# A change to a kernel

A Trainium2 kernel in raw Bass. Each change is traced through the code before it is run; then its result is given, and at the end why.

## The inputs

From the reference program:

~~~python
kernel_name = 'mk_decoder_preln_d2_seqx_r8_5e5c4a'
~~~

The reference program's inputs, by name, type and shape:

~~~text
x: float32 [4, 256, 256]
ctx_512: float32 [4, 256, 64]
L0_attn_q_w: float32 [2048, 256]
L0_attn_q_b: float32 [2048]
L0_attn_k_w: float32 [2048, 256]
L0_attn_k_b: float32 [2048]
L0_attn_v_w: float32 [2048, 256]
L0_attn_v_b: float32 [2048]
L0_attn_a_w: float32 [16, 256]
L0_attn_a_b: float32 [16]
L0_attn_b_w: float32 [16, 256]
L0_attn_b_b: float32 [16]
L0_attn_og_w: float32 [2048, 256]
L0_attn_o_w: float32 [256, 2048]
L0_attn_o_b: float32 [256]
L0_xattn_W_k: float32 [64, 64]
L0_xattn_b_k: float32 [64]
L0_xattn_ln_gamma: float32 [256]
L0_xattn_ln_beta: float32 [256]
L0_ffn_U: float32 [8, 256, 64]
L0_ffn_V: float32 [8, 64, 256]
L0_ffn_W1: float32 [256, 256]
L0_ffn_b1: float32 [256]
L0_ffn_W2: float32 [256, 8]
L0_ffn_b2: float32 [8]
L1_attn_Wqkv_w: float32 [768, 256]
L1_attn_Wqkv_b: float32 [768]
L1_attn_out_w: float32 [256, 256]
L1_attn_out_b: float32 [256]
L1_xattn_Wq: float32 [2048, 256]
L1_xattn_w_kc_q: float32 [16, 128, 192]
L1_xattn_w_kc_kv: float32 [16, 128, 64]
L1_xattn_W_qr: float32 [16, 192, 64]
L1_xattn_W_kr: float32 [16, 64, 64]
L1_xattn_Wo: float32 [256, 2048]
L1_ffn_w_gate: float32 [256, 8]
L1_ffn_w_gate_up: float32 [8, 256, 256]
L1_ffn_w_down: float32 [8, 128, 256]
L1_ffn_w_sh_gate_up: float32 [256, 1024]
L1_ffn_w_sh_down: float32 [512, 256]
~~~

## The kernel

This version passes the check below. Parts that the changes do not touch are left out, as marked.

~~~python
from contextlib import ExitStack, contextmanager
import concourse.bass as bass
from concourse import mybir
F32 = mybir.dt.float32
F32R = mybir.dt.float32r
ALU = mybir.AluOpType
ACT = mybir.ActivationFunctionType
AX_X = mybir.AxisListType.X
ds = bass.ds
P = 128
B, S, D = 4, 256, 256
T = B * S
NT = T // P
KT = D // P
# ... lines 15 to 25 left out
PAIRS = H1 // 2
ALL = PAIRS * B
OUT_AT = 5
BEHIND = 3
RING = 8
# ... lines 31 to 34 left out
CHUNKS = 2 * HP2
STEPS = 2 * CHUNKS
NQ = 32
BLOCKS = Q2 // NQ
TILES = 2 * Q2 // P
# ... lines 40 to 42 left out
E6, I6, SH6 = 8, 128, 512
SF = SH6 // P
UNITS = E6 + SF
# ... lines 46 to 61 left out
def ln_before(s, b):
    return B + WOVEN.index((s, b)) if s in (1, 2, 3) else B * s + b
class Chain:
    def __init__(self, eng, sem):
        self.eng, self.sem, self.n, self.loop = eng, sem, 0, None
    def value(self):
        if self.loop is None:
            return self.n
        i, first, start, per = self.loop
# ... lines 71 to 114 left out
        "a_w": tiles(g["L1_attn_Wqkv_w"].T),
# ... lines 116 to 158 left out
def decoder(nc, a, out):
    with ExitStack() as kept:
        def sb(name, shape, dt=F32):
            return kept.enter_context(nc.sbuf_tensor(name, shape, dt))
        def passing(stack, name, shape, dt=F32):
            return stack.enter_context(nc.sbuf_tensor(name, shape, dt))
        def sem(name):
            return kept.enter_context(nc.semaphore(name))
        bank = [kept.enter_context(nc.psum_tensor(f"bank{n}", [P, 512], F32)) for n in range(8)]
        X = sb("X", [P, NT, D])
        HN = sb("HN", [P, NT, D])
        HT = sb("HT", [P, KT, T])
# ... lines 171 to 179 left out
        with ExitStack() as at_end:
            passing(at_end, "big_first_half", [P, 8192])
            down_hi, down_lo = [passing(at_end, n, [P, E6, D], F32R) for n in ("down_hi", "down_lo")]
# ... lines 183 to 189 left out
        work = sb("work", [P, 9216])
        with ExitStack() as late:
            passing(late, "o_w_first_half", [P, H0 // 2, D])
            lat_hi, lat_lo = passing(late, "lat_hi", [P, T], F32R), passing(late, "lat_lo", [P, T], F32R)
        o_w = sb("o_w", [P, H0, D])
        with ExitStack() as late:
            x_lo = passing(late, "x_lo", [P, KT, T], F32R)
# ... lines 197 to 237 left out
        latT = sb("latT", [P, T])
# ... lines 239 to 270 left out
        wq = big[:, 12288:12288 + H2 * D].rearrange("p (h i) -> p h i", h=H2)
        wkc = work[:, 5376:5376 + H2 * Q2].rearrange("p (h q) -> p h q", h=H2)
        A = big[:, 0:HP2 * KT * 2 * Q2].rearrange("p (m k c) -> p m k c", m=HP2, k=KT)
        a_b = sb("a_b", [P, 6])
        a_bs = sb("a_bs", [P, 6])
        a_par = sb("a_par", [P, 2])
        aob_row = sb("aob_row", [P, D])
        a_q = work[:, 0:1024].rearrange("p (j m t) -> p j m t", j=2, m=KT)
        a_k = [work[:, 1024:2048].rearrange("p (o m t) -> p o m t", o=2, m=KT),
               o_w[:, H0 // 2:H0 // 2 + 4, :].rearrange("p (o m) t -> p o m t", o=2)]
        a_vT = work[:, 2048:2560].rearrange("p (m t) -> p m t", m=KT)
# ... lines 282 to 284 left out
        a_p = work[:, 4672:4672 + RING * TB * S].rearrange("p (n t s) -> p n t s", n=RING, t=TB)
        a_cT = HN[:, TB:2 * TB, :]
        a_pT = big[:, 8192:12288].rearrange("p (n l t) -> p n l t", n=8, l=TB)
        a_nm = sb("a_nm", [P, RING, TB])
        a_sum = sb("a_sum", [P, RING, TB])
        a_rc = sb("a_rc", [P, RING, TB])
        AS = [b[:, :].rearrange("p (t s) -> p t s", t=TB) for b in (bank[2], bank[3], bank[0], bank[6])]
# ... lines 292 to 297 stand in the diff
        l_rot = work[:, 3072:4608].rearrange("p (o t) -> p o t", o=TILES)
        l_p = work[:, 4608:6656].rearrange("p (n t l) -> p n t l", n=4, t=TB)
        l_pT = work[:, 6656:8704].rearrange("p (n j l t) -> p n j l t", n=2, j=2, l=TB)
        l_cT = big[:, 8192:16384].rearrange("p (m t) -> p m t", m=HP2)
# ... lines 302 to 304 left out
        LQ = bank[0:2]
# ... lines 306 to 311 left out
        e_gate = sb("e_gate", [P, KT, E6])
        e_rev = sb("e_rev", [P, E6])
        e_gu = big[:, 0:4096].rearrange("p (k e f) -> p k e f", k=KT, e=E6)
        e_sgu = big[:, 4096:6144].rearrange("p (k f) -> p k f", k=KT)
        e_dn = big[:, 6144:8192].rearrange("p (e d) -> p e d", e=E6)
        e_r = work[:, 8704:8704 + 6 * NT * E6].rearrange("p (n t e) -> p n t e", n=6, t=NT)
# ... lines 318 to 325 left out
        EL = bank[2][:, 0:NT * E6].rearrange("p (t e) -> p t e", t=NT)
        with ExitStack() as early:
            H_hi, H_lo = passing(early, "H_hi", [P, KT, T], F32R), passing(early, "H_lo", [P, KT, T], F32R)
            W_hi, W_lo = [passing(early, n, [P, 2, KT, 4 * D0], F32R) for n in ("W_hi", "W_lo")]
        with ExitStack() as last:
            E_hi = passing(last, "E_hi", [P, KT, T], F32R)
            passing(last, "Gw_end", [P, 1024])
            US_hi = passing(last, "US_hi", [P, KT, 2, SH6], F32R)
        Gw = sb("Gw", [P, HP2, TILES, P])
        with ExitStack() as mid:
            f_wvu = passing(mid, "f_wvu", [P, 2048])
            gam_row = passing(mid, "gam_row", [P, S])
            bet_row = passing(mid, "bet_row", [P, S])
            f_w1 = passing(mid, "f_w1", [P, KT, D])
            f_sel = passing(mid, "f_sel", [FK, FM, P])
            a_ow = passing(mid, "a_ow", [P, KT, D])
            a_w = passing(mid, "a_w", [P, KT, 3 * D])
        f_v = f_wvu[:, 0:1024].rearrange("p (k c) -> p k c", k=KT)
# ... lines 344 to 349 stand in the diff
        shared_hi = sb("shared_hi", [P, SF, D], F32R)
        def unit_part(u, of_experts, of_shared):
            if u < SF:
                return of_shared[:, :, :, u * P:u * P + P]
            return of_experts[:, :, u - SF]
        def unit_weights(u):
            if u < SF:
# ... lines 357 to 363 stand in the diff
        ld_w = sem("ld_w")
        ld_first = [sem(f"ld_first{n}") for n in range(2)]
        ld_b = [sem(f"ld_b{j}") for j in range(2)]
        h_hi = sem("h_hi")
# ... lines 368 to 375 left out
        ln_h = sem("ln_h")
        ln_tr = sem("ln_tr")
        ln_ht = sem("ln_ht")
# ... lines 379 to 411 left out
        ld_6 = sem("ld_6")
# ... lines 413 to 442 left out
        fo_read = sem("fo_read")
# ... lines 444 to 455 left out
        at_od = sem("at_od")
        as_rc = sem("as_rc")
        ap_ok = sem("ap_ok")
        ac_mm = sem("ac_mm")
# ... lines 460 to 464 left out
        xl_ok = sem("xl_ok")
        ah_ok = sem("ah_ok")
        al_ok = sem("al_ok")
        lb_mm = sem("lb_mm")
        lb_rot = sem("lb_rot")
        lb_add = sem("lb_add")
        lat_r = sem("lat_r")
# ... lines 472 to 494 left out
        eg_ok = sem("eg_ok")
# ... lines 496 to 499 left out
        d_hi = sem("d_hi")
        d_lo = sem("d_lo")
# ... lines 502 to 509 left out
        def _(sp):
# ... lines 511 to 520 left out
            for dst, src in ((ctxT, "ctxT"), (wk_T[:, :], "wk_T"), (bk_col[:, :], "bk")):
                sp.dma_start(dst, a[src]).then_inc(ld_cx, 16)
# ... lines 523 to 534 left out
            for dst, src in ((ctx_tok, "ctx"), (cos_k, "cos_k"), (sin_k, "sin_k")):
                sp.dma_start(dst, a[src]).then_inc(ld_k, 16)
            sp.wait_ge(pj_mm, NT * H0)
            for dst, src in ((gam_row, "gam"), (bet_row, "bet")):
                sp.dma_start(dst[:, :], a[src].partition_broadcast(P)).then_inc(ld_2, 16)
            for dst, src in ((f_w1[:], "f_w1"), (f_b1[:], "f_b1"), (f_w2[:], "f_w2"), (f_sel[:], "f_sel"), (f_v, "f_v"), (f_u, "f_u")):
                sp.dma_start(dst, a[src]).then_inc(ld_3, 16)
            sp.dma_start(f_b2[:, :], a["f_b2"].partition_broadcast(P)).then_inc(ld_3, 16)
            for dst, src in ((a_w, "a_w"), (a_b, "a_b"), (a_par, "a_par"), (a_ow, "a_ow"), (e_gate, "e_gate")):
                sp.dma_start(dst[:], a[src]).then_inc(ld_4, 16)
            for dst, src in ((aob_row, "aob"), (e_rev, "e_rev")):
                sp.dma_start(dst[:, :], a[src].partition_broadcast(P)).then_inc(ld_4, 16)
# ... lines 547 to 550 left out
            for dst, src in ((qr_T, "qr_T"), (kr_T, "kr_T")):
                sp.dma_start(dst, a[src]).then_inc(ld_g, 16)
            sp.dma_start(wq, a["wq"]).then_inc(ld_a, 16)
            for dst, src in ((kc_kv, "kc_kv"), (wo_T, "wo_T")):
                sp.dma_start(dst, a[src]).then_inc(ld_p, 16)
# ... lines 556 to 561 left out
            sp.wait_ge(lb_rot, TILES * CHUNKS)
            sp.dma_start(e_dn, a["e_dn"]).then_inc(ld_6, 16)
            for b in range(B):
                sp.wait_ge(ey_ok, E6 * b + E6)
# ... lines 566 to 568 left out
        def _(pool):
            nc.gpsimd.memset(half[:, :], -0.5).then_inc(consts, 1)
            pool.wait_ge(consts, 1)
            def ln_power(s, b, place=None):
                at = TB * b if place is None else place
                pool.wait_ge(ln_ve, ln_before(s, b) + 1)
                nc.gpsimd.tensor_tensor(ln_r[:, at:at + TB], ln_var[:, at:at + TB], half[:, 0:TB],
                                        ALU.pow).then_inc(ln_pw, 1)
            def weights_lo(h, j, src):
                pool.wait_ge(w_hi, h + 1)
                nc.gpsimd.tensor_tensor(W_lo[:, j].rearrange("p k c -> p (k c)"), src,
                                        W_hi[:, j].bitcast(F32).rearrange("p k c -> p (k c)"), ALU.subtract).then_inc(w_lo, 1)
# ... lines 581 to 594 left out
            pool.wait_ge(ln_h, B)
# ... lines 596 to 626 left out
            pool.wait_ge(fo_read, B)
            nc.gpsimd.memset(work[:, 2560:4672], 0.0).then_inc(consts, 1)
            pool.wait_ge(ln_h, 4 * B)
            pool.wait_ge(ld_4, 16 * 7)
            nc.gpsimd.tensor_tensor(X[:, :, :], X[:, :, :], aob_row[:, :].unsqueeze(1).broadcast_to([P, NT, D]),
                                    ALU.add).then_inc(x_bias, 1)
            def normalise(K):
                pool.wait_ge(as_rc, K + 1)
                for n in (2 * K, 2 * K + 1):
                    nc.gpsimd.tensor_tensor(a_p[:, n % RING], a_p[:, n % RING],
                                            a_rc[:, n % RING, :].unsqueeze(2).broadcast_to([P, TB, S]), ALU.mult).then_inc(ap_ok, 1)
            def latent_input_lo(b):
                pool.wait_ge(xh_ok, b + 1)
                pool.wait_ge(ln_ht, ln_before(4, b) + 1)
                cols = slice(b * S, b * S + S)
                nc.gpsimd.tensor_tensor(x_lo[:, :, cols], HT[:, :, cols], x_hi[:, :, cols].bitcast(F32), ALU.subtract).then_inc(xl_ok, 1)
            def fused_lo(p, k):
                pool.wait_ge(ah_ok, KT * p + k + 1)
                nc.gpsimd.tensor_tensor(A_lo[:, p % 2, k, :], A[:, p, k, :], A_hi[:, p % 2, k, :].bitcast(F32), ALU.subtract).then_inc(al_ok, 1)
            for K in range(ALL):
                b, k = divmod(K, PAIRS)
                if b and k == OUT_AT:
                    ln_power(4, b - 1, 0)
                normalise(K)
                if b > 1 and k == 0:
                    latent_input_lo(b - 2)
# ... lines 653 to 662 stand in the diff
                for j in range(2):
                    n = (2 * s + j) % 4
                    nc.gpsimd.tensor_tensor(l_p[:, n], l_p[:, n], l_rc[:, n, :].unsqueeze(2).broadcast_to([P, TB, S]),
                                            ALU.mult).then_inc(lp_ok, 1)
            def layer_norm_lo(b):
                pool.wait_ge(e_hi, b + 1)
                cols = slice(b * S, b * S + S)
                nc.gpsimd.tensor_tensor(E_lo[:, :, cols], HT[:, :, cols], E_hi[:, :, cols].bitcast(F32), ALU.subtract).then_inc(e_lo, 1)
            def unit_lo(u):
                pool.wait_ge(u_hi, u + 1)
                for k in range(KT):
                    ins = nc.gpsimd.tensor_tensor(unit_part(u, UE_lo, US_lo)[:, k], unit_weights(u)[:, k],
                                                  unit_part(u, UE_hi, US_hi)[:, k].bitcast(F32), ALU.subtract)
                ins.then_inc(u_lo, 1)
            def shared_down_lo(n):
                pool.wait_ge(ds_hi, 1)
                nc.gpsimd.tensor_tensor(shared_lo[:, n], e_sdn[:, n], shared_hi[:, n].bitcast(F32), ALU.subtract).then_inc(ds_lo, 1)
# ... lines 680 to 688 stand in the diff
                    rotated((s + 3) // 2)
                if s == STEPS - 1:
                    ln_power(5, 0)
                scaled(s)
# ... lines 693 to 715 stand in the diff
            def ln_stats(s, b, place=None):
                at = TB * b if place is None else place
                two = slice(at, at + TB)
                for i in range(TB):
                    ins = nc.vector.bn_stats(ln_stat[:, at + i, :], X[:, ds(TB * b + i, 1), :].rearrange("p o c -> p (o c)"))
                link(ins)
                if place is not None:
# ... lines 723 to 726 left out
                nc.vector.tensor_scalar(ln_var[:, two], ln_mv[:, two, 1], LN_EPS, None, ALU.add).then_inc(ln_ve, 1)
            def ln_apply(s, b, place=None):
                at = TB * b if place is None else place
                two = slice(at, at + TB)
                v.wait_ge(ln_pw, ln_before(s, b) + 1)
# ... lines 732 to 740 left out
                ins.then_inc(ln_h, 1)
# ... lines 742 to 747 left out
            def input_lo(b):
                v.wait_ge(h_hi, b + 1)
                cols = slice(b * S, b * S + S)
                nc.vector.tensor_tensor(H_lo[:, :, cols], bank[6 + b % 2][:, :].rearrange("p (k t) -> p k t", k=KT),
                                        H_hi[:, :, cols].bitcast(F32), ALU.subtract).then_inc(h_lo, 1)
# ... lines 753 to 794 left out
            def take_tile(h, j, t, after, bias_after):
# ... lines 796 to 800 left out
                nc.vector.tensor_tensor(qk_tok[t // 4][:, t % 4, :], PJ[t % 3][:, 0:2 * D0], qkv_b[:, j, 0:2 * D0],
                                        ALU.add).then_inc(qkv_ok, 1)
                nc.vector.tensor_tensor(v_tok[:, j, t, :], PJ[t % 3][:, 2 * D0:3 * D0], qkv_b[:, j, 2 * D0:3 * D0],
                                        ALU.add).then_inc(pj_read, 1)
            def head_rows(h, j, after, pairs):
                for t in range(NT):
# ... lines 807 to 818 left out
                    if t == 4:
# ... lines 820 to 822 left out
                        if after == 1:
                            v.wait_ge(kvn_mm, 1)
                            nc.vector.tensor_tensor(kv[:, :, :], bank[5][:, :].rearrange("p (t c) -> p t c", t=NT),
                                                    bk_row[:, :].unsqueeze(1).broadcast_to([P, NT, XC]), ALU.add).then_inc(kvn_ok, 1)
# ... lines 827 to 848 left out
            nc.vector.tensor_scalar(w, u, 1.0, None, ALU.add).then_inc(bt_w, 1)
# ... lines 850 to 879 left out
            def similarity(b):
# ... lines 881 to 890 left out
                nc.vector.tensor_scalar(x_v[:, 0, :], x_mv[:, :, 1], X0_EPS, None, ALU.add).then_inc(xs_ve, 1)
# ... lines 892 to 917 left out
            def mixture(b):
# ... lines 919 to 923 left out
                nc.vector.tensor_tensor(lg, lg, f_st[:, 0, :].unsqueeze(2).broadcast_to(wide), ALU.subtract).then_inc(fl_ex, 1)
# ... lines 925 to 934 left out
            def add_mixture(b):
                v.wait_ge(fo_mm, b + 1)
                nc.vector.tensor_tensor(X[:, TB * b:TB * b + TB, :], X[:, TB * b:TB * b + TB, :], FO, ALU.add).then_inc(fo_read, 1)
                v.wait_ge(fo_read, b + 1)
            def add_out(t):
                v.wait_ge(o_mm, t + 1)
                nc.vector.tensor_tensor(X[:, t, :], X[:, t, :], bank[t % 2][:, 0:D], ALU.add).then_inc(o_read, 1)
# ... lines 942 to 964 left out
            nc.vector.tensor_scalar(a_bs[:, 4:6], a_b[:, 2:4], a_par[:, 1:2], None, ALU.mult).then_inc(a_bias, 1)
# ... lines 966 to 995 left out
            def value_rows(b):
                v.wait_ge(av_tr, b + 1)
                for n in range(TB * KT):
                    src = bank[1][:, n * P:n * P + P].rearrange("p (g o c) -> p o g c", g=4, o=2)
# ... lines 1000 to 1022 left out
            def attend_self(b):
                v.wait_ge(ao_mm, b + 1)
                xb = X[:, ds(TB * b, TB), :]
                src = AB if b < B - 1 else AB_last
# ... lines 1027 to 1033 left out
            def rope_wide(n, o):
                i = TILES * n + o
                v.wait_ge(lb_mm, i + 1)
                if o == 0 and n:
                    v.wait_ge(lb_add, n)
                nc.vector.tensor_tensor(l_pr[:, 2 * o:2 * o + 2, :].rearrange("p n (b s) -> p n b s", b=2),
                                        LQ[i % 2][:, :].rearrange("p (b s) -> p b s", b=2).unsqueeze(1).broadcast_to([P, 2, 2, S]),
                                        rope[:, 2 * o:2 * o + 2, :].unsqueeze(2).broadcast_to([P, 2, 2, S]),
                                        ALU.mult).then_inc(lb_rot, 1)
            def rope_mixed(n):
                i = TILES * n + 2
                v.wait_ge(lb_mm, i + 1)
                src = LQ[i % 2][:, :].rearrange("p (b s) -> p b s", b=2)
                out = l_pr[:, 4:6, :].rearrange("p n (b s) -> p n b s", b=2)
                low, high = slice(0, P // 2), slice(P // 2, P)
                nc.vector.tensor_tensor(out[:, 0], src, rope[:, 4, :].unsqueeze(1).broadcast_to([P, 2, S]), ALU.mult)
                for at, to in ((low, high), (high, low)):
                    ins = nc.vector.tensor_tensor(out[to, 1], src[at], rope[at, 5, :].unsqueeze(1).broadcast_to([P // 2, 2, S]),
                                                  ALU.mult)
                ins.then_inc(lb_rot, 1)
            def query_lo(n):
                for j in range(2):
                    at, to = slice(XC * j, XC * j + XC), slice(XC - XC * j, 2 * XC - XC * j)
                    v.wait_ge(lu_hi, 2 * n + j + 1)
                    nc.vector.tensor_tensor(l_u[to, n % 2, j, :], LU[at, :], l_u[at, n % 2, j, :].bitcast(F32),
                                            ALU.subtract).then_inc(lu_ok, 1)
# ... lines 1060 to 1063 left out
            def row_scale(s):
                two = slice(2 * s % 4, 2 * s % 4 + 2)
                v.wait_ge(ls_exp, 2 * s + 2)
                nc.vector.reciprocal(l_rc[:, two, :], l_sum[:, two, :]).then_inc(ls_rc, 1)
            def add_latent(t):
                v.wait_ge(lf_mm, t + 1)
                nc.vector.tensor_tensor(X[:, t, :], X[:, t, :], LF[t][:, 0:D], ALU.add).then_inc(lf_read, 1)
# ... lines 1071 to 1084 stand in the diff
                if s % 2 == 0:
                    n = (s + 4) // 2
                    if n < CHUNKS:
                        rope_wide(n, 1)
                    row_scale(s)
                    if n < CHUNKS:
                        rope_mixed(n)
                else:
                    n = (s + 5) // 2
                    if s // 2 + 1 < CHUNKS:
                        query_lo(s // 2 + 1)
                    if s == STEPS - 1:
                        ln_apply(5, 0)
                    row_scale(s)
                    if n < CHUNKS:
                        rope_wide(n, 0)
                if s >= STEPS - 2:
                    b = s - (STEPS - 2)
# ... lines 1103 to 1117 left out
            def route_logits():
                v.wait_ge(er_mm, B)
                link(nc.vector.tensor_reduce(mx, EL, AX_X, ALU.max))
                nc.vector.tensor_tensor(lg, EL, mx.unsqueeze(2).broadcast_to(wide), ALU.subtract).then_inc(er_sub, 1)
            def route_first():
                v.wait_ge(er_exp, 1)
                link(nc.vector.tensor_reduce(sm, ex, AX_X, ALU.add))
# ... lines 1125 to 1127 left out
            def route_second():
                link(nc.vector.scalar_tensor_tensor(out=lg.rearrange("p t e -> p (t e)"), in0=one1.rearrange("p t e -> p (t e)"),
                                                    scalar=-4.0, in1=p.rearrange("p t e -> p (t e)"), op0=ALU.mult, op1=ALU.add))
                first_best(lg, b2, one2, sc, mi)
            def route_weights():
                link(nc.vector.tensor_tensor(one1, one1, one2, ALU.add))
                link(nc.vector.tensor_tensor(sm, b1, b2, ALU.add))
                link(nc.vector.reciprocal(rc, sm))
                link(nc.vector.tensor_scalar(rc, rc, 0.5, None, ALU.mult))
                link(nc.vector.tensor_tensor(p, p, one1, ALU.mult))
# ... lines 1138 to 1145 stand in the diff
                                        ALU.subtract).then_inc(ea_lo, 1)
            def gated_unit(b, u):
                U = UNITS * b + u
                n = u % 2
                v.wait_ge(eg_th, U + 1)
                link(nc.vector.scalar_tensor_tensor(out=e_sg[:, n, :], in0=e_th[:, n, :], scalar=1.0, in1=EG[n][:, 0, :],
                                                    op0=ALU.add, op1=ALU.mult))
                nc.vector.tensor_tensor(e_act[:, n, :], e_sg[:, n, :], EG[n][:, 1, :], ALU.mult).then_inc(eg_ok, 1)
            def add_expert(b, e):
                v.wait_ge(ed_mm, UNITS * b + SF + e + 1)
                if e:
                    v.wait_ge(ey_ok, E6 * b + e)
                else:
                    v.wait_ge(es_ok, b + 1)
                for t in range(TB):
                    xt = X[:, ds(TB * b + t, 1), :].rearrange("p o d -> p (o d)")
                    ins = nc.vector.scalar_tensor_tensor(out=xt, in0=EY[e % 2][:, t, :],
                                                         scalar=e_comb[:, ds(TB * b + t, 1), e].rearrange("p o -> p o"), in1=xt,
                                                         op0=ALU.mult, op1=ALU.add)
                ins.then_inc(ey_ok, 1)
            def add_shared(b):
                v.wait_ge(ed_mm, UNITS * b + SF)
                for t in range(TB):
                    xt = X[:, ds(TB * b + t, 1), :].rearrange("p o d -> p (o d)")
                    ins = nc.vector.scalar_tensor_tensor(out=xt, in0=ES[t][:, 0:D], scalar=0.5, in1=xt,
                                                         op0=ALU.mult, op1=ALU.add)
                ins.then_inc(es_ok, 1)
            def moe_batch(b, after):
                for u in range(UNITS):
                    if after or u:
                        gated_lo(UNITS * b + u - 1, UNITS + u - 1)
                    gated_unit(b, u)
                    if u < 2 and after:
                        add_expert(b - 1, E6 - 2 + u)
                    if u == SF + 1:
                        add_shared(b)
                    if u >= SF + 2:
                        add_expert(b, u - SF - 2)
                    if not after:
                        if u == 2:
                            route_logits()
                        if u == 3:
                            route_first()
                        if u == 4:
# ... lines 1190 to 1199 stand in the diff
            add_latent(6)
            ln_apply(5, 2)
            add_latent(7)
            v.wait_ge(lf_read, NT)
            ln_rows(5, 3)
            moe_batch(0, False)
            with nc.vector.Fori(1, B) as b, link.over(b, 1, B, UNITS):
                moe_batch(b, True)
            gated_lo(UNITS * B - 1, UNITS - 1)
            add_expert(B - 1, E6 - 2)
            add_expert(B - 1, E6 - 1)
        @block.scalar
        def _(act):
            def ln_columns(s, b, src):
                act.wait_ge(ln_tr, ln_before(s, b) + 1)
                nc.scalar.copy(HT[:, :, ds(S * b, S)], src[:, :].rearrange("p (k t) -> p k t", k=KT)).then_inc(ln_ht, 1)
            def weights_hi(h, j, after, src=w_new):
                if src is w_new:
# ... lines 1218 to 1222 left out
                nc.scalar.copy(W_hi[:, j].rearrange("p k c -> p (k c)"), src).then_inc(w_hi, 1)
            def input_hi(b):
                act.wait_ge(ln_tr, b + 1)
                nc.scalar.copy(H_hi[:, :, b * S:b * S + S], bank[6 + b % 2][:, :].rearrange("p (k t) -> p k t", k=KT)).then_inc(h_hi, 1)
# ... lines 1227 to 1229 left out
            def context_columns_T(n):
                act.wait_ge(ld_cx, 16 * 4)
                act.wait_ge(kvt_mm, n + 1)
                nc.scalar.activation(kvT[:, 512 * n:512 * n + 512], bank[5 - n][0:XC, :], ACT.Identity,
                                     bias=bk_col[:, :]).then_inc(kvt_ok, 1)
# ... lines 1235 to 1248 left out
            def columns(h, n):
                act.wait_ge(tq_mm, 4 * h + n + 1)
                nc.scalar.copy(qkT[:, :, n * S:n * S + S], TQ).then_inc(tq_ok, 1)
# ... lines 1252 to 1293 left out
            def latent_turned(n):
                act.wait_ge(lat_mm, n + 1)
                nc.scalar.copy(latT[:, 512 * n:512 * n + 512], bank[2 + n][:, :]).then_inc(latT_ok, 1)
            for n in range(2):
                latent_turned(n)
            def context_out(b):
                act.wait_ge(xo_mm, b + 1)
                nc.scalar.activation(x_oT[:, b % 2, :], XO[0:XC, 0:S], ACT.Copy, scale=X0_SCALE).then_inc(xo_ok, 1)
# ... lines 1302 to 1313 left out
            def ranks(b, n):
                act.wait_ge(fx_mm, 2 * b + n + 1)
                nc.scalar.copy(f_vx[:, 2 * n:2 * n + 2, :], FX[n]).then_inc(fx_ok, 1)
# ... lines 1317 to 1319 left out
            def mixture_columns(b):
                act.wait_ge(fa_tr, b + 1)
                nc.scalar.copy(f_aT, FT).then_inc(fa_T, 1)
# ... lines 1323 to 1382 left out
            keep_next(12, 13)
            mixture_columns(3)
            keep_next(14, 17)
            ln_columns(3, 2, turned)
# ... lines 1387 to 1404 stand in the diff
                next_columns(0, kind)
            ln_columns(3, B - 1, bank[7])
            def context_columns(b, m):
                act.wait_ge(ac_mm, KT * b + m + 1)
                nc.scalar.copy(a_cT[:, m, :], AC[:, m, :]).then_inc(ac_T, 1)
            def attend_exps(K):
                b, k = divmod(K, PAIRS)
                if BEHIND <= K < ALL + BEHIND:
                    act.wait_ge(at_mm, 2 * (K - BEHIND) + 1)
                    nc.scalar.copy(a_pT[:, 2 * ((K - BEHIND) % 4)], AT[0]).then_inc(at_ev, 1)
                for n in (2 * K, 2 * K + 1):
                    if K < ALL:
                        act.wait_ge(as_nm, n + 1)
                        for t in range(TB):
                            ins = nc.scalar.activation(a_p[:, n % RING, t, :], AS[n % 4][:, t, :], ACT.Exp,
                                                       bias=a_nm[:, n % RING, t:t + 1], accum_out=a_sum[:, n % RING, t:t + 1])
# ... lines 1421 to 1424 left out
                        context_columns(b - 1, 0)
                if b < B - 1 and k in PROJECTED[0:3]:
                    next_columns(b + 1, PROJECTED.index(k))
                if 1 <= b < B and k == LN_AT:
# ... lines 1429 to 1434 stand in the diff
                nc.scalar.copy(HT[:, :, S * b:S * b + S], src[:, :].rearrange("p (k t) -> p k t", k=KT)).then_inc(ln_ht, 1)
            def fused_hi(p, k):
                if p >= 2:
                    act.wait_ge(lb_mm, TILES * last_use(p - 2) + TILES)
                nc.scalar.copy(A_hi[:, p % 2, k, :], A[:, p, k, :]).then_inc(ah_ok, 1)
            for K in range(ALL + BEHIND):
                attend_exps(K)
            context_columns(B - 1, 1)
            def query_hi(n):
                act.wait_ge(lu_mm, n + 1)
                for j in range(2):
                    at = slice(XC * j, XC * j + XC)
                    nc.scalar.copy(l_u[at, n % 2, j, :], LU[at, :]).then_inc(lu_hi, 1)
            def step_exps(s):
                for j in range(2):
                    act.wait_ge(ls_nm, 2 * s + j + 1)
                    n = (2 * s + j) % 4
                    for t in range(TB):
                        ins = nc.scalar.activation(l_p[:, n, t, :], LS[j][:, t, :], ACT.Exp, bias=l_nm[:, n, t:t + 1],
                                                   accum_out=l_sum[:, n, t:t + 1])
                    ins.then_inc(ls_exp, 1)
            def turned(s, j):
                act.wait_ge(lt_mm, 2 * s + j + 1)
                nc.scalar.copy(l_pT[:, s % 2, j], LT[j]).then_inc(lt_ok, 1)
            def chunk_attended(n):
                p, c = chunk(n)
                act.wait_ge(lv_mm, n + 1)
                nc.scalar.copy(l_cT[:, p, 2 * S * c:2 * S * c + 2 * S], LC[:, :, :].rearrange("p n t -> p (n t)")).then_inc(lc_ok, 1)
            def attended(s):
                p, b = step(s)
                act.wait_ge(lv_mm, attended_by(s))
                nc.scalar.copy(l_cT[:, p, b * S:b * S + S], LC[:, s % 2, :]).then_inc(lc_ok, 1)
            def layer_norm_hi(b):
                ln_columns(5, b, LNB[b])
                act.wait_ge(ln_ht, ln_before(5, b) + 1)
# ... lines 1470 to 1477 stand in the diff
                    query_hi(s // 2 + 1)
                if s < STEPS:
                    step_exps(s)
                if 1 <= s <= STEPS:
# ... lines 1482 to 1486 left out
                if 1 <= s <= STEPS:
# ... lines 1488 to 1492 left out
                if s == 6:
                    act.wait_ge(ld_s, 16)
                    nc.scalar.copy(shared_hi[:, :, :], e_sdn[:, :, :]).then_inc(ds_hi, 1)
                if s == STEPS - 1:
                    layer_norm_hi(0)
                if s == STEPS + 1:
                    layer_norm_hi(1)
                if s == STEPS - 2:
# ... lines 1501 to 1513 stand in the diff
                    act.wait_ge(ed_mm, U - 2)
                nc.scalar.copy(act_hi[:, n % 3], e_act[:, n % 2]).then_inc(ea_hi, 1)
# ... lines 1516 to 1526 stand in the diff
            for u in range(2, UNITS):
                gated_hi(u - 1, u - 1, u >= 4)
                if u == 3:
                    route_exp()
                if u == 4:
                    down_weights_hi(1)
                unit_tanh(0, u)
            with nc.scalar.Fori(1, B) as b:
                for u in range(UNITS):
                    gated_hi(UNITS * b + u - 1, UNITS + u - 1, True)
                    unit_tanh(b, u)
            gated_hi(UNITS * B - 1, UNITS - 1, True)
        @block.tensor
        def _(pe):
            mm = nc.tensor.matmul
            def ln_turn(s, b, dst, place=None, behind=1):
                if s or b >= 2:
                    pe.wait_ge(ln_ht, ln_before(s, b) - behind)
                pe.wait_ge(ln_h, ln_before(s, b) + 1)
# ... lines 1546 to 1550 left out
                ins.then_inc(ln_tr, 1)
# ... lines 1552 to 1554 left out
            def beta_product(b):
                if b == 0:
                    pe.wait_ge(ld_bt, 16 * 2)
                pe.wait_ge(ln_ht, b + 1)
# ... lines 1559 to 1564 left out
            def context_keys(n):
# ... lines 1566 to 1568 left out
                mm(bank[5 - n][0:XC, :], wk_T[:, :], ctxT[:, 512 * n:512 * n + 512], start=True, stop=True).then_inc(kvt_mm, 1)
# ... lines 1570 to 1587 left out
            def project_gate(h, j, n, after):
                if not after:
                    pe.wait_ge(ln_ht, n + 3)
# ... lines 1591 to 1661 left out
            def context_product(b):
                pe.wait_ge(ln_ht, ln_before(1, b) + 1)
# ... lines 1664 to 1685 left out
            def ffn_hidden(b):
                pe.wait_ge(ln_ht, ln_before(2, b) + 1)
# ... lines 1688 to 1720 left out
            def ffn_out(b):
                pe.wait_ge(fa_ok, 2 * b + 2)
                if b:
                    pe.wait_ge(fo_read, b)
# ... lines 1725 to 1742 left out
            def product_M(dst, n):
                if n == 0:
                    pe.wait_ge(ld_p, 16 * 2)
                for m in range(2 * n, 2 * n + 2):
                    for j in range(2):
                        ins = mm(dst[j * XC:j * XC + XC, (m % 2) * D:(m % 2) * D + D], kc_kv[:, 2 * m + j, :], wo_T[:, 2 * m + j, :],
# ... lines 1749 to 1759 left out
                    product_A(WP[i % 2], m // KT, m % KT)
                else:
                    product_M(WP[i % 2], m)
            def fuse_next(first, last):
# ... lines 1764 to 1780 stand in the diff
                    for t in range(TB):
                        for m in range(KT):
                            ins = nc.tensor.transpose(bank[1][:, t * D + m * P:t * D + m * P + P], a_vT[:, m, t * P:t * P + P], ident[:, :])
                    ins.then_inc(av_tr, 1)
# ... lines 1785 to 1911 left out
            def quad_values(Q):
# ... lines 1913 to 1924 left out
                if k % 2:
                    ins.then_inc(ac_mm, 1)
# ... lines 1927 to 1934 left out
            def latent_tile(n, o):
                p, c = chunk(n)
                i = TILES * n + o
                if o == 0 and n == first_use(p):
                    pe.wait_ge(al_ok, KT * p + KT)
                if o == 0:
                    pe.wait_ge(xl_ok, 2 * c + 2)
                if i >= 2:
                    pe.wait_ge(lb_rot, i - 1)
                for k in range(KT):
                    for m, (a_part, x_part) in enumerate(((A_hi, x_hi), (A_hi, x_lo), (A_lo, x_hi))):
                        ins = mm(LQ[i % 2][:, :], a_part[:, p % 2, k, o * P:o * P + P], x_part[:, k, 512 * c:512 * c + 512],
                                 start=(k == 0 and m == 0), stop=(k == KT - 1 and m == 2))
                ins.then_inc(lb_mm, 1)
            for K in range(ALL + BEHIND + 1):
                b, k = divmod(K, PAIRS)
                if K < ALL:
                    pair_scores(K)
                if BEHIND <= K < ALL + BEHIND:
# ... lines 1954 to 1956 left out
                if 1 <= b < B and k == OUT_AT:
                    pe.wait_ge(av_ok, min(b + 2, B))
                    project_out(b - 1, AB)
# ... lines 1960 to 1963 left out
                    quad_values((K - BEHIND) // 2 - 1)
                if K == ALL:
                    pe.wait_ge(as_exp, H1 * B)
                    latent_tile(0, 0)
# ... lines 1968 to 1973 stand in the diff
                if n:
                    pe.wait_ge(lu_ok, 2 * n)
                for o in range(TILES):
                    ins = mm(LU[:, :], Gw[:, chunk(n)[0], o, :], l_rot[:, o, :], start=(o == 0), stop=(o == TILES - 1))
                ins.then_inc(lu_mm, 1)
            def step_scores(s):
                b, n = step(s)[1], s // 2
                at = S * (b % 2)
# ... lines 1982 to 1984 left out
                for j in range(2):
                    for t in range(TB):
                        for m, part in enumerate((lat_hi, lat_lo)):
                            ins = mm(LS[j][:, t, :], l_u[:, n % 2, j, at + t * P:at + t * P + P], part[:, b * S:b * S + S],
# ... lines 1989 to 2015 left out
            def latent_out(t):
                pe.wait_ge(lc_ok, attended_by((STEPS - 6, STEPS - 5, STEPS - 2, STEPS - 1)[t // TB]))
                if t >= 2:
                    pe.wait_ge(lf_read, 5 if t == 7 else min(t, 4) - 1)
                for m in range(HP2):
                    ins = mm(LF[t][:, 0:D], l_cT[:, m, t * P:t * P + P], Mw[:, m, :], start=(m == 0), stop=(m == HP2 - 1))
                ins.then_inc(lf_mm, 1)
            def expert_up(b, u, after):
                U = UNITS * b + u
                if after or u >= 2:
                    pe.wait_ge(eg_ok, U - 1)
# ... lines 2027 to 2030 left out
                for gu in range(2):
                    for k in range(KT):
                        w_hi, w_lo = unit_part(u, UE_hi, US_hi), unit_part(u, UE_lo, US_lo)
                        for m, (w_part, x_part) in enumerate(((w_hi, E_hi), (w_hi, E_lo), (w_lo, E_hi))):
                            ins = mm(EG[u % 2][:, gu, :], w_part[:, k, gu, :], x_part[:, k, ds(b * S, S)],
                                     start=(k == 0 and m == 0), stop=(k == KT - 1 and m == 2))
                ins.then_inc(eg_mm, 1)
            def router(b):
                pe.wait_ge(ln_ht, ln_before(5, max(b, 1)) + 1)
                for t in range(TB * b, TB * b + TB):
# ... lines 2041 to 2055 stand in the diff
            pe.wait_ge(ac_T, KT * B)
# ... lines 2057 to 2062 stand in the diff
                    step_values(s - 2)
                if 1 <= s <= STEPS:
                    step_turn(s - 1, 0)
                if s % 2 == 0 and s // 2 + 2 < CHUNKS:
                    latent_tile(s // 2 + 2, 2)
                if s % 2 and (s + 5) // 2 < CHUNKS:
                    latent_tile((s + 5) // 2, 0)
                if 1 <= s <= STEPS:
                    step_turn(s - 1, 1)
                if s % 2 == 0 and s // 2 + 1 < CHUNKS:
                    latent_query(s // 2 + 1)
                if s % 2 and (s + 5) // 2 < CHUNKS:
                    latent_tile((s + 5) // 2, 1)
                if s in (STEPS - 3, STEPS - 2):
                    for t in {STEPS - 3: (0, 1), STEPS - 2: (2, 3)}[s]:
                        latent_out(t)
                if s == STEPS - 1:
                    pe.wait_ge(lu_ok, 2 * CHUNKS)
# ... lines 2081 to 2094 left out
            def expert_down(b, u, after):
                pe.wait_ge(ea_lo, UNITS * b + u + 1)
                if not after:
                    if u < SF:
                        pe.wait_ge(ds_lo, SF)
                    else:
                        pe.wait_ge(d_lo, (u - SF) // 4 + 1)
                if u == 0 and after:
                    pe.wait_ge(es_ok, b)
                if u >= SF and (after or u >= SF + 2):
                    pe.wait_ge(ey_ok, E6 * b + u - SF - 1)
# ... lines 2106 to 2144 left out
~~~

## The check

Each version is built for the chip and then run in the instruction-level simulator with its race detector on. The run must end, and the outputs must be finite and agree with the reference within bounds. A version can fail by a data race, a semaphore race, a deadlock, NaN or inf, wrong values, a read of memory that it has not written, or a refusal by the build. The simulator fills memory that was never written with NaN and refuses most reads of bytes that still belong to an earlier tile. The race detector takes semaphore waits and drains, with what follows from them, as order. Queue order serves between TensorE's matmuls and transposes, except in the row-tile case below; on another engine it does not order a compute instruction's write after an earlier compute instruction's read, whatever the distance. It also counts as data races, when nothing orders them, two engines on one PSUM bank and 32-partition quadrant, reads included; two matmuls from different row tiles of one tiling mode into one bank and quadrant; and two Pool instructions in which different Q7 cores both read or both write the same 16 partitions, the cores being counted from each operand's start partition. A wait on an engine's compute instruction covers its earlier compute instructions. Most reads of SBUF or PSUM bytes last written under another tensor's name are refused, padding included.

## Change 1, to the kernel above

~~~diff
--- before.py
+++ after.py
@@ -292,6 +292,7 @@
         AT = [b[:, :].rearrange("p (l t) -> p l t", l=TB) for b in bank[4:6]]
         AC = bank[7][:, :].rearrange("p (m t) -> p m t", m=KT)
         AB = bank[1][:, :].rearrange("p (m t) -> p m t", m=KT)
+        AB_first = [b[:, :].rearrange("p (m t) -> p m t", m=KT) for b in (bank[1], bank[4], bank[5])]
         AB_last = bank[2][:, :].rearrange("p (m t) -> p m t", m=KT)
         rope = big[:, 6144:6144 + 6 * S].rearrange("p (n s) -> p n s", n=6)
         l_pr = work[:, 0:3072].rearrange("p (n t) -> p n t", n=6)
@@ -344,6 +345,8 @@
         f_u = f_wvu[:, 1024:2048].rearrange("p (m d) -> p m d", m=FM)
         x_hi = sb("x_hi", [P, KT, T], F32R)
         l_u = sb("l_u", [P, 2, 2, 512], F32R)
+        with ExitStack() as last:
+            down_first_hi, down_first_lo = [passing(last, n, [P, E6 // 2, D], F32R) for n in ("down_first_hi", "down_first_lo")]
         A_hi = sb("A_hi", [P, 2, KT, 2 * Q2], F32R)
         A_lo = sb("A_lo", [P, 2, KT, 2 * Q2], F32R)
         e_sdn = sb("e_sdn", [P, SF, D])
@@ -357,7 +360,13 @@
                 return e_sgu[:, :, :].rearrange("p k (g f) -> p k g f", g=2)[:, :, :, u * P:u * P + P]
             return e_gu[:, :, u - SF, :].rearrange("p k (g f) -> p k g f", g=2)
         def down_part(u, of_experts, of_shared):
-            return of_shared[:, u, :] if u < SF else of_experts[:, u - SF, :]
+            if u < SF:
+                return of_shared[:, u, :]
+            first = down_first_hi if of_experts is down_hi else down_first_lo
+            return first[:, u - SF, :] if u < SF + E6 // 2 else of_experts[:, u - SF, :]
+        def down_half(n, of_experts):
+            first = down_first_hi if of_experts is down_hi else down_first_lo
+            return of_experts[:, E6 // 2:E6] if n else first[:, :]
         ld_x = [sem(f"ld_x{b}") for b in range(B)]
         ld_c = sem("ld_c")
         ld_1 = sem("ld_1")
@@ -653,10 +662,12 @@
                 if A_AT < K <= A_AT + 4:
                     fused_lo((K - A_AT - 1) // KT, (K - A_AT - 1) % KT)
             def rotated(n):
-                pool.wait_ge(lb_rot, TILES * n + 3)
+                pool.wait_ge(lb_rot, TILES * n + (3 if n else 2))
                 if n:
                     pool.wait_ge(lu_mm, n)
                 nc.gpsimd.tensor_tensor(l_rot[:, 0:2, :], l_pr[:, 0:2, :], l_pr[:, 2:4, :], ALU.add)
+                if n == 0:
+                    pool.wait_ge(lb_rot, 3)
                 nc.gpsimd.tensor_tensor(l_rot[:, 2, :], l_pr[:, 4, :], l_pr[:, 5, :], ALU.add).then_inc(lb_add, 1)
             def scaled(s):
                 pool.wait_ge(ls_rc, s + 1)
@@ -680,9 +691,8 @@
             latent_input_lo(B - 2)
             pool.wait_ge(lat_r, 1)
             nc.gpsimd.tensor_tensor(lat_lo[:, :], latT[:, :], lat_hi[:, :].bitcast(F32), ALU.subtract).then_inc(lat_r, 1)
+            rotated(0)
             ln_power(4, B - 1, 0)
-            rotated(0)
-            latent_input_lo(B - 1)
             rotated(1)
             for s in range(STEPS):
                 if s % 2 and (s + 3) // 2 < CHUNKS:
@@ -693,23 +703,25 @@
                 if s % 4 == 0 and 2 <= s // 4 + 2 < HP2:
                     for k in range(KT):
                         fused_lo(s // 4 + 2, k)
-                if s >= STEPS - 2:
-                    unit_lo(2 * (s - STEPS + 2))
-                    unit_lo(2 * (s - STEPS + 2) + 1)
+                if s == STEPS - 2:
+                    unit_lo(0)
+                    unit_lo(1)
                 if 8 <= s < 8 + 2 * SF and s % 2 == 0:
                     shared_down_lo((s - 8) // 2)
             ln_power(5, 1)
             pool.wait_ge(ln_h, ln_before(5, 1) + 1)
             layer_norm_lo(0)
-            for u in range(4, 9):
+            for u in range(2, 6):
                 unit_lo(u)
+            layer_norm_lo(1)
             ln_power(5, 2)
-            for u in range(9, UNITS):
+            for u in range(6, 11):
                 unit_lo(u)
             ln_power(5, 3)
-            pool.wait_ge(ln_h, ln_before(5, 3) + 1)
-            for b in range(1, B):
-                layer_norm_lo(b)
+            pool.wait_ge(eg_ok, 8)
+            layer_norm_lo(2)
+            unit_lo(11)
+            layer_norm_lo(3)
         @block.vector
         def _(v):
             link = Chain(v, dve)
@@ -1071,14 +1083,18 @@
             v.wait_ge(ld_t, 16)
             rope_wide(0, 0)
             rope_wide(0, 1)
+            rope_mixed(0)
             attend_self(B - 1)
             ln_stats(4, B - 1, 0)
-            rope_mixed(0)
             ln_apply(4, B - 1, 0)
             rope_wide(1, 0)
             rope_wide(1, 1)
+            v.wait_ge(ln_ht, 5 * B)
+            last_batch = slice((B - 1) * S, B * S)
+            nc.vector.tensor_tensor(x_lo[:, :, last_batch], bank[3][:, :].rearrange("p (k t) -> p k t", k=KT),
+                                    x_hi[:, :, last_batch].bitcast(F32), ALU.subtract).then_inc(xl_ok, 1)
+            query_lo(0)
             rope_mixed(1)
-            query_lo(0)
             rope_wide(2, 0)
             for s in range(STEPS):
                 row_max(s)
@@ -1138,8 +1154,8 @@
                 link(nc.vector.tensor_tensor(e_comb[:, :, :], p, rc.unsqueeze(2).broadcast_to(wide), ALU.mult))
             def down_weights_lo(n):
                 v.wait_ge(d_hi, n + 1)
-                nc.vector.tensor_tensor(down_lo[:, 4 * n:4 * n + 4], e_dn[:, 4 * n:4 * n + 4],
-                                        down_hi[:, 4 * n:4 * n + 4].bitcast(F32), ALU.subtract).then_inc(d_lo, 1)
+                nc.vector.tensor_tensor(down_half(n, down_lo), e_dn[:, 4 * n:4 * n + 4],
+                                        down_half(n, down_hi).bitcast(F32), ALU.subtract).then_inc(d_lo, 1)
             def gated_lo(U, n):
                 v.wait_ge(ea_hi, U + 1)
                 nc.vector.tensor_tensor(act_lo[:, n % 3], e_act[:, n % 2], act_hi[:, n % 3].bitcast(F32),
@@ -1190,10 +1206,10 @@
                             route_second()
                         if u == 5:
                             route_weights()
-                            down_weights_lo(0)
                         if u == 8:
                             down_weights_lo(1)
             add_latent(4)
+            down_weights_lo(0)
             add_latent(5)
             v.wait_ge(lf_read, 6)
             ln_stats(5, 2)
@@ -1387,18 +1403,19 @@
             keep_next(18, 27)
             def next_columns(b, kind):
                 act.wait_ge(a_mm, 3 * b + kind + 1)
+                src = AB if b else AB_first[kind]
                 if kind == 0:
                     for m in range(KT):
-                        ins = nc.scalar.activation(a_q[:, b % 2, m, :], AB[:, m, :], ACT.Identity, bias=a_bs[:, m:m + 1],
+                        ins = nc.scalar.activation(a_q[:, b % 2, m, :], src[:, m, :], ACT.Identity, bias=a_bs[:, m:m + 1],
                                                    scale=D1 ** -0.5)
                 elif kind == 1:
                     for o in range(2):
                         for m in range(KT):
-                            ins = nc.scalar.activation(a_k[b % 2][:, o, m, :], AB[:, m, :], ACT.Identity,
+                            ins = nc.scalar.activation(a_k[b % 2][:, o, m, :], src[:, m, :], ACT.Identity,
                                                        bias=a_bs[:, 2 + 2 * o + m:3 + 2 * o + m], scale=a_par[:, o:o + 1])
                 else:
                     for m in range(KT):
-                        ins = nc.scalar.activation(a_vT[:, m, :], AB[:, m, :], ACT.Identity, bias=a_b[:, 4 + m:5 + m])
+                        ins = nc.scalar.activation(a_vT[:, m, :], src[:, m, :], ACT.Identity, bias=a_b[:, 4 + m:5 + m])
                 ins.then_inc(a_ok, 1)
             act.wait_ge(a_bias, 1)
             for kind in range(3):
@@ -1429,6 +1446,8 @@
                     latent_columns(b - 1, bank[1])
                 if A_AT <= K < A_AT + 4:
                     fused_hi((K - A_AT) // KT, (K - A_AT) % KT)
+                if K == ALL:
+                    nc.scalar.copy(lat_hi[:, :], latT[:, :]).then_inc(lat_r, 1)
             def latent_columns(b, src):
                 act.wait_ge(ln_tr, ln_before(4, b) + 1)
                 nc.scalar.copy(x_hi[:, :, S * b:S * b + S], src[:, :].rearrange("p (k t) -> p k t", k=KT)).then_inc(xh_ok, 1)
@@ -1470,8 +1489,8 @@
                 nc.scalar.copy(E_hi[:, :, b * S:b * S + S], HT[:, :, b * S:b * S + S]).then_inc(e_hi, 1)
             def unit_hi(u):
                 nc.scalar.copy(unit_part(u, UE_hi, US_hi), unit_weights(u)).then_inc(u_hi, 1)
-            nc.scalar.copy(lat_hi[:, :], latT[:, :]).then_inc(lat_r, 1)
-            latent_columns(B - 1, bank[3])
+            act.wait_ge(ln_tr, ln_before(4, B - 1) + 1)
+            nc.scalar.copy(x_hi[:, :, S * (B - 1):S * B], bank[3][:, :].rearrange("p (k t) -> p k t", k=KT)).then_inc(ln_ht, 1)
             query_hi(0)
             for s in range(STEPS + 2):
                 if s % 2 and s // 2 + 1 < CHUNKS:
@@ -1501,13 +1520,13 @@
                     act.wait_ge(lu_mm, CHUNKS)
                     act.wait_ge(ld_u, 32)
                 if s >= STEPS - 2:
-                    for u in ((0, 1), (2, 3), (4, 5, 6, 7), (8, 9, 10, 11))[s - STEPS + 2]:
+                    for u in ((0, 1), (), (2, 3, 4, 5), (6, 7, 8, 9, 10, 11))[s - STEPS + 2]:
                         unit_hi(u)
             def route_exp():
                 act.wait_ge(er_sub, 1)
                 nc.scalar.activation(e_r[:, 1], e_r[:, 0], ACT.Exp).then_inc(er_exp, 1)
             def down_weights_hi(n):
-                nc.scalar.copy(down_hi[:, 4 * n:4 * n + 4], e_dn[:, 4 * n:4 * n + 4]).then_inc(d_hi, 1)
+                nc.scalar.copy(down_half(n, down_hi), e_dn[:, 4 * n:4 * n + 4]).then_inc(d_hi, 1)
             def gated_hi(U, n, after):
                 act.wait_ge(eg_ok, U + 1)
                 if after:
@@ -1516,11 +1535,12 @@
             def unit_tanh(b, u):
                 act.wait_ge(eg_mm, UNITS * b + u + 1)
                 nc.scalar.activation(e_th[:, u % 2, :], EG[u % 2][:, 0, :], ACT.Tanh, scale=0.5).then_inc(eg_th, 1)
+            act.wait_ge(ld_6, 16)
+            act.wait_ge(lb_mm, TILES * CHUNKS)
+            down_weights_hi(0)
             layer_norm_hi(2)
             unit_tanh(0, 0)
-            act.wait_ge(ld_6, 16)
             act.wait_ge(lf_mm, NT)
-            down_weights_hi(0)
             unit_tanh(0, 1)
             gated_hi(0, 0, False)
             layer_norm_hi(3)
@@ -1764,17 +1784,18 @@
                 for i in range(first, last + 1):
                     fuse(i)
             def project(b, kind):
-                if kind:
+                if kind and (b or kind == 3):
                     pe.wait_ge(a_ok, 3 * b + kind)
                 elif not b:
                     pe.wait_ge(ln_ht, ln_before(3, 0) + 1)
+                    pe.wait_ge(fo_read, B)
                 else:
                     pe.wait_ge(av_ok, b)
                     pe.wait_ge(ln_ht, 4 * B + max(0, b - 2))
                 if kind < 3:
                     for m in range(KT):
                         for k in range(KT):
-                            ins = mm(AB[:, m, :], a_w[:, k, kind * D + m * P:kind * D + m * P + P], HT[:, k, b * S:b * S + S],
+                            ins = mm((AB if b else AB_first[kind])[:, m, :], a_w[:, k, kind * D + m * P:kind * D + m * P + P], HT[:, k, b * S:b * S + S],
                                      start=(k == 0), stop=(k == KT - 1))
                     ins.then_inc(a_mm, 1)
                 else:
@@ -1968,6 +1989,7 @@
                 if K == ALL + 2:
                     pe.wait_ge(ln_ht, ln_before(4, B - 2) + 1)
                     latent_tile(0, 1)
+            latent_tile(0, 2)
             project_out(B - 1, AB_last)
             def latent_query(n):
                 pe.wait_ge(lb_add, n + 1)
@@ -2041,15 +2063,13 @@
                     for k in range(KT):
                         ins = mm(EL[:, t, :], HT[:, k, t * P:t * P + P], e_gate[:, k, :], start=(k == 0), stop=(k == KT - 1))
                 ins.then_inc(er_mm, 1)
-            latent_tile(0, 2)
             latent_tile(1, 0)
             latent_tile(1, 1)
             pe.wait_ge(ao_read, B)
+            latent_query(0)
             ln_turn(4, B - 1, bank[3], 0, 0)
-            latent_query(0)
             latent_tile(1, 2)
             latent_tile(2, 0)
-            latent_tile(2, 1)
             pe.wait_ge(lat_r, 2)
             pe.wait_ge(ln_ht, 5 * B)
             pe.wait_ge(at_ev, ALL)
@@ -2057,6 +2077,8 @@
             for s in range(STEPS + 2):
                 if s < STEPS:
                     step_scores(s)
+                if s == 0:
+                    latent_tile(2, 1)
                 if s >= 3 and s % 2 and (s - 3) // 2 < JOINED:
                     chunk_values((s - 3) // 2)
                 if s - 2 >= 2 * JOINED:
~~~

### Trace

1. Inventory, in diff order.
- `AB_first`: views of banks 1, 4, 5.
- `down_first_hi`/`down_first_lo`: [P, 4, 256] F32R, on the bytes of A_hi/A_lo.
- `down_part`, `down_half`: unit and half selectors.
- `rotated(0)`: first add after lb_rot 2, second after 3.
- Pool: `rotated(0)` ahead of `ln_power(4, B - 1, 0)`; `latent_input_lo(B - 1)` gone; later unit_lo and layer_norm_lo reordered, with an eg_ok wait.
- DVE: `rope_mixed(0)` earlier, new x_lo subtract from bank 3 (xl_ok), `query_lo(0)` earlier, `down_weights_lo(0)` after `add_latent(4)`.
- ACT: `next_columns` sources; lat_hi copy at K == ALL; x_hi copy raises ln_ht; unit_hi regrouped; `down_weights_hi(0)` earlier with an lb_mm wait.
- PE: `project` waits and banks; `latent_tile(0, 2)`, `latent_query(0)`, `latent_tile(2, 1)` moved.

2. AB_first. For b = 0, kinds 0..2 write banks 1, 4, 5 after `pe.wait_ge(fo_read, B)`. ACT reads `AB_first[kind]` after a_mm kind+1, so each kind reads the bank it was given. Kind 3 still waits a_ok 3 and then transposes into bank 1, whose kind-0 reads are covered by a_ok 3. Later users of banks 4 and 5 (AT) are in left-out lines; the first transposes need exponentials that ACT issues after these reads.

3. down_first. TILES is 3 (l_rot ends at 4608, 1536 floats of 512), so Q2 = 192 and A_hi is 2·2·384·4 = 6144 bytes. The two new tensors take 8192 bytes, over A_hi and the front of A_lo. ACT writes down_first_hi after `act.wait_ge(lb_mm, TILES * CHUNKS)`, which covers every matmul reading A_hi/A_lo, and Pool's reads through al_ok. DVE writes the low half after d_hi 1. Units 4..7 select rows 0..3 of `first`, units 8..11 rows 4..7 of the old tensors, matching `down_half(1)`. No clash here.

4. Tail deadlock check. Pool waits eg_ok 8 before unit_lo(11). Gated units 0..7 need u_lo 8 at most, and unit_lo(6..10) precede that wait. `expert_up(0, 11)` itself waits eg_ok 10, so it cannot block the eighth gate. ln_power(5,3) also precedes the wait. What E_lo shares bytes with is left out, so the dropped ln_h wait cannot be judged from the printed lines.

5. xl_ok now has Pool (three) and DVE (one) increments. Can DVE's one meet a wait for 2? It follows ln_ht 20, fed by ACT after `ln_turn(4, B - 1)` on PE, which PE issues after `latent_tile(0, 0)` has already met xl_ok 2. The wait for 4 takes all of them. The DVE operation has one PSUM input, which the Trainium skill's PSUM page allows (at most one), and ACT's read of bank 3 is ordered before it by ln_ht. That closes.

6. lat_hi at K == ALL. lat_hi sits at the second half of o_w, the bytes of a_k[1], used by batch 3's scores. ACT has by then passed as_nm for n = 2·ALL-1, which follows all scores. The write is ordered. But lat_r now reaches 1 before `context_columns(B - 1, 1)`; formerly it came after, and so carried ac_mm, the end of the value matmuls, to Pool.

7. `rotated(0)`. The first add writes `l_rot[:, 0:2, :]`, which is work 3072..4096. Who used these bytes before? Pool clears `work[:, 2560:4672]` to zero; a_vT ends at 2560 and a_p begins at 4672, so the gap holds the zero-padded value rows that value_rows fills for quad_values. The layout line itself is left out, so the place of the value rows has to be taken from the zeroed range. The rows that a second-half quad reads likely meet 3072..4096.

8. Which event frees them? Take PE's loop, BEHIND = 3. At K = ALL it issues `latent_tile(0, 0)`, at K = ALL+2 `latent_tile(0, 1)`, and at K = ALL+3 `quad_values((K - BEHIND) // 2 - 1)`, that is quad ALL/2 - 1, the last one, of batch 3's second half. So the last quad is issued after latent_tile(0, 1).

9. Now Pool's waits before the add: xh_ok and ln_ht in latent_input_lo(B - 2), lat_r 1, then lb_rot 2. lb_rot 2 comes from `rope_wide(0, 1)`, which waits lb_mm 2, that is latent_tile(0, 1). A wait on that covers earlier PE work, not the later quad. lat_r 1 is ACT's copy at K == ALL, before the last pairs are even evacuated. DVE's printed lines before rope_wide are only `v.wait_ge(ld_t, 16)`; its evacuation of the last transposes comes before the quad, not after it. Does anything else hold Pool back? Its loop ends with `normalise(ALL - 1)`, also upstream of the quad.

10. The former order ran through `ln_power(4, B - 1, 0)`: ln_ve after `attend_self(B - 1)`, after ao_mm B, after project_out, after all quads; and also through lat_r. Both paths are now gone for the first add. The second add waits lb_rot 3, hence lb_mm 3 from latent_tile(0, 2), which PE issues after its loop; that one, and rope_mixed(0)'s write of work 2048..3072, are covered. The exposed access is the first add alone.

11. Remaining places. latent_tile(2, 0) waits lb_rot 5, met by rope_wide(1, 1); latent_tile(2, 1) waits 6, met by rope_mixed(1), and DVE issues that before its step loop. latent_query(0) needs lb_add 1 from rotated(0), and query_hi(0)/query_lo(0) follow it. No cycle appears.

12. Weighing: one fault stands, Pool writing work 3072..4096 with nothing ordering it after TensorE's last value matmuls reading there. It is independent of timing for a detector that, between two engines, takes only waits and drains, with what follows from them, as order. The layout of the value rows is left out, which leaves some doubt, but the zeroed range fixes their place. The forecast is a data race in SBUF.

Verdict before the run: it fails with a data race (chance of passing: 14 in 100).

### Result

The version failed with a data race.

~~~text
RaceCondition: Single-core race (core 0)
WRITE(work) without proper synchronization with prior op READ(work) which is PE instruction #2511, but this WRITE is only synchronized with PE instructions through #2510.
Prior Instruction I-6450 :  PE Matmult wait:S[at_od]>=32 out=[dt.float32@bank7_set+256:[[512, 32], [1, 256]]] in=[dt.float32@big_set+10240:[[16384, 128], [1, 256]], dt.float32@work_set+4000:[[9216, 128], [1, 32]]] start_tensor_calc=False stop_tensor_calc=False tile_size=(128, 32) tile_position=(0, 0) 
Current Instruction I-401 :  PL TensorTensor wait:S[lb_rot]>=2 out=[dt.float32@work_set+3072:[[9216, 128], [1, 1024]]] in=[dt.float32@work_set:[[9216, 128], [1, 1024]], dt.float32@work_set+1024:[[9216, 128], [1, 1024]]] op=AluOpType.add 
~~~

## Trying a fix

Steps 7 to 10 found it: the Pool add waiting `lb_rot` 2 writes work 3072 to 4095; PE matmul #2511 reads 4000 to 4031 for bank7, and coverage stops at #2510. Pool needs the last quad's completion, `ac_mm` at `KT * B`; waiting there keeps the split add.

~~~diff
--- before.py
+++ after.py
@@ -692,4 +692,5 @@
             pool.wait_ge(lat_r, 1)
             nc.gpsimd.tensor_tensor(lat_lo[:, :], latT[:, :], lat_hi[:, :].bitcast(F32), ALU.subtract).then_inc(lat_r, 1)
+            pool.wait_ge(ac_mm, KT * B)
             rotated(0)
             ln_power(4, B - 1, 0)
~~~

The eighth `ac_mm` increment is the one `context_columns(B - 1, 1)` already awaits, so the count is reachable and covers all value matmuls. Those need Pool's `normalise` results, which precede the wait, and neither `lb_add` nor `ln_power(4, B - 1, 0)`, so no cycle appears. The remaining risk is a second fault in the moved tail: bytes of `E_lo`, or banks of `LU` and `LS`, whose layouts are left out. Chance of passing: 77 in 100.

The patched version passed the check.

The pass confirms that `ac_mm` at 8 is reached and orders the first add after the value matmuls; the patched version was not run on a chip. It cures the fault. It gives up overlap of that add with the last quads, but keeps the add free of lb_rot 3. Waiting lb_rot 3 for both adds, since `latent_tile(0, 2)` follows PE's loop, would also order them, but undoes the split. The `ac_mm` increment's full placement is left out.

## Why change 1 failed

The deciding rule is that a wait covers PE instructions only up to the last one that its count rests on, directly or through other engines; it does not order a matmul issued later. The message shows that reach: the write is synchronised through #2510, and the read is #2511.

Before the change three orders protected these lines: lb_rot 3 from a tile that PE issued after its loop, `ln_power(4, B - 1, 0)` ahead of `rotated(0)`, and lat_r after `context_columns(B - 1, 1)`.

A chip is exposed too: the Trainium skill's architecture overview says engines run in parallel and calls unsynchronised access to the same memory a real hazard. Wrong values on a chip: not run.

The trace in hindsight. The forecast was right. Steps 8 to 10 decided it, and they hold.

Step 7 took the place of the value rows from the zeroed range, since the layout line is left out. The columns that the message shows being read, 4000 to 4031, lie in that range.

Step 5 leaned on `chunk`, which is left out, for which tile waits xl_ok 4; step 2 leaned on unprinted users of banks 4 and 5. The patched version keeps both changes and passes, so those doubts, and the cycles questioned in steps 4 and 11, are settled for the check.

To carry over. When a wait is lowered so that an operation starts earlier, recount which producer instruction the new value reaches, and look for readers of the overwritten bytes that the other engine issues after it. List as well the orders that moved neighbours used to carry.
